# Attention output projection with zero-padded per-head operands, and the timing of the position-table cast

A Trainium2 kernel in raw Bass, reviewed for correctness before it was run.

## The reference

~~~python
import numpy as np
import jax
import jax.numpy as jnp
def _softmax(x, axis=-1):
    return jax.nn.softmax(x, axis=axis)
def _gelu(x):
    return jax.nn.gelu(x, approximate=True)
def _silu(x):
    return jax.nn.silu(x)
def _sigmoid(x):
    return jax.nn.sigmoid(x)
def _layernorm(x, axis=-1, eps=1e-05):
    m = jnp.mean(x, axis=axis, keepdims=True)
    v = jnp.var(x, axis=axis, keepdims=True)
    return (x - m) / jnp.sqrt(v + eps)
def _scatter_add(tgt, idx, src, axis=0):
    return tgt.at[idx].add(src)
def _segment_sum(src, seg, n):
    return jax.ops.segment_sum(src, seg, n)
kernel_name = 'mk_sandwich_d1_jaxref_r4_20619d'
def setup_inputs(seed: int=0):
    np.random.seed(seed)
    _w = jnp.asarray
    def _L0_attn_setup():
        import math
        import jax, jax.numpy as jnp
        import numpy as np
        B, S, D = (2, 512, 256)
        N_HEADS, D_KV = (16, 64)
        INNER = N_HEADS * D_KV
        NUM_BUCKETS = 32
        MAX_DISTANCE = 128
        def _relative_position_bucket(relative_position, num_buckets=NUM_BUCKETS, max_distance=MAX_DISTANCE):
            nb = num_buckets // 2
            rel_buckets = (relative_position > 0).astype(jnp.int32) * nb
            rp = jnp.abs(relative_position)
            max_exact = nb // 2
            is_small = rp < max_exact
            rp_safe = jnp.maximum(rp, 1)
            rp_if_large = max_exact + (jnp.log(rp_safe.astype(jnp.float32) / max_exact) / math.log(max_distance / max_exact) * (nb - max_exact)).astype(jnp.int32)
            rp_if_large = jnp.minimum(rp_if_large, nb - 1)
            return rel_buckets + jnp.where(is_small, rp, rp_if_large)
        def compute_bias(rel_bias, q_len, k_len):
            ctx = jnp.arange(q_len)[:, None]
            mem = jnp.arange(k_len)[None, :]
            buckets = _relative_position_bucket(mem - ctx)
            values = rel_bias[buckets]
            return jnp.transpose(values, (2, 0, 1))[None]
        key = jax.random.key(seed)
        ks = jax.random.split(key, 6)
        s = 1.0 / math.sqrt(D)
        return {'hidden_states': jax.random.normal(ks[0], (B, S, D), jnp.float32), 'wq': jax.random.normal(ks[1], (D, INNER), jnp.float32) * s, 'wk': jax.random.normal(ks[2], (D, INNER), jnp.float32) * s, 'wv': jax.random.normal(ks[3], (D, INNER), jnp.float32) * s, 'wo': jax.random.normal(ks[4], (INNER, D), jnp.float32) * s, 'rel_bias': jax.random.normal(ks[5], (NUM_BUCKETS, N_HEADS), jnp.float32) * 0.1}
    _L0_attn_in = _L0_attn_setup()
    def _L0_ffn_setup():
        import jax, jax.numpy as jnp
        import numpy as np
        NEG_INF = -1e+30
        K = 2
        key = jax.random.key(seed)
        ks = jax.random.split(key, 5)
        B, S, D, O, E = (8, 512, 256, 256, 8)
        scale = 1.0 / np.sqrt(D)
        return {'x': jax.random.normal(ks[0], (B, S, D), dtype=jnp.float32), 'gate_w': jax.random.normal(ks[1], (E, D), dtype=jnp.float32) * scale, 'gate_b': jnp.zeros((E,), dtype=jnp.float32), 'expert_w': jax.random.normal(ks[2], (E, O, D), dtype=jnp.float32) * scale, 'expert_b': jnp.zeros((E, O), dtype=jnp.float32)}
    _L0_ffn_in = _L0_ffn_setup()
    _d = {'L0_attn_hidden_states': _L0_attn_in['hidden_states'], 'L0_attn_wq': _L0_attn_in['wq'], 'L0_attn_wk': _L0_attn_in['wk'], 'L0_attn_wv': _L0_attn_in['wv'], 'L0_attn_wo': _L0_attn_in['wo'], 'L0_attn_rel_bias': _L0_attn_in['rel_bias'], 'L0_ffn_gate_w': _L0_ffn_in['gate_w'], 'L0_ffn_gate_b': _L0_ffn_in['gate_b'], 'L0_ffn_expert_w': _L0_ffn_in['expert_w'], 'L0_ffn_expert_b': _L0_ffn_in['expert_b']}
    _x0 = _d['L0_attn_hidden_states']
    _d['L0_attn_hidden_states'] = jax.random.normal(jax.random.fold_in(jax.random.key(seed), 1), (2, 2048, 256), dtype=_x0.dtype)
    del _x0
    return _d
def reference(L0_attn_hidden_states, L0_attn_wq, L0_attn_wk, L0_attn_wv, L0_attn_wo, L0_attn_rel_bias, L0_ffn_gate_w, L0_ffn_gate_b, L0_ffn_expert_w, L0_ffn_expert_b):
    def _L0_attn_ref(hidden_states, wq, wk, wv, wo, rel_bias):
        import math
        import jax, jax.numpy as jnp
        import numpy as np
        B, S, D = (2, 512, 256)
        N_HEADS, D_KV = (16, 64)
        INNER = N_HEADS * D_KV
        NUM_BUCKETS = 32
        MAX_DISTANCE = 128
        def _relative_position_bucket(relative_position, num_buckets=NUM_BUCKETS, max_distance=MAX_DISTANCE):
            nb = num_buckets // 2
            rel_buckets = (relative_position > 0).astype(jnp.int32) * nb
            rp = jnp.abs(relative_position)
            max_exact = nb // 2
            is_small = rp < max_exact
            rp_safe = jnp.maximum(rp, 1)
            rp_if_large = max_exact + (jnp.log(rp_safe.astype(jnp.float32) / max_exact) / math.log(max_distance / max_exact) * (nb - max_exact)).astype(jnp.int32)
            rp_if_large = jnp.minimum(rp_if_large, nb - 1)
            return rel_buckets + jnp.where(is_small, rp, rp_if_large)
        def compute_bias(rel_bias, q_len, k_len):
            ctx = jnp.arange(q_len)[:, None]
            mem = jnp.arange(k_len)[None, :]
            buckets = _relative_position_bucket(mem - ctx)
            values = rel_bias[buckets]
            return jnp.transpose(values, (2, 0, 1))[None]
        b, s, _ = hidden_states.shape
        def shape(x):
            return x.reshape(b, s, N_HEADS, D_KV).transpose(0, 2, 1, 3)
        q = shape(hidden_states @ wq)
        k = shape(hidden_states @ wk)
        v = shape(hidden_states @ wv)
        scores = jnp.einsum('bhqd,bhkd->bhqk', q, k)
        position_bias = compute_bias(rel_bias, s, s)
        scores = scores + position_bias
        attn = jax.nn.softmax(scores.astype(jnp.float32), axis=-1).astype(scores.dtype)
        out = jnp.einsum('bhqk,bhkd->bhqd', attn, v)
        out = out.transpose(0, 2, 1, 3).reshape(b, s, INNER)
        return out @ wo
    def _L0_ffn_ref(x, gate_w, gate_b, expert_w, expert_b):
        import jax, jax.numpy as jnp
        import numpy as np
        NEG_INF = -1e+30
        K = 2
        pooled = x.mean(axis=1)
        logits = pooled @ gate_w.T + gate_b
        topk_vals, _ = jax.lax.top_k(logits, K)
        min_topk = topk_vals[:, -1:]
        masked = jnp.where(logits < min_topk, -jnp.inf, logits)
        gates = jax.nn.softmax(masked, axis=-1)
        expert_out = jax.nn.gelu(jnp.einsum('bsd,eod->beso', x, expert_w) + expert_b[None, :, None, :], approximate=False)
        return jnp.einsum('be,beso->bso', gates, expert_out)
    x = L0_attn_hidden_states
    x = x + _layernorm(_L0_attn_ref(_layernorm(x, axis=-1), L0_attn_wq, L0_attn_wk, L0_attn_wv, L0_attn_wo, L0_attn_rel_bias), axis=-1)
    x = x + _layernorm(_L0_ffn_ref(_layernorm(x, axis=-1), L0_ffn_gate_w, L0_ffn_gate_b, L0_ffn_expert_w, L0_ffn_expert_b), axis=-1)
    return x
_drawn_inputs = setup_inputs
def setup_inputs(seed=0):
    import zlib
    import numpy as np
    out = dict(_drawn_inputs(seed))
    spreads = {'L0_ffn_gate_b': (0.0, 0.1), 'L0_ffn_expert_b': (0.0, 0.1)}
    factors = {'L0_attn_rel_bias': 3.224}
    for name, (base, spread) in spreads.items():
        noise = np.random.default_rng([zlib.crc32(name.encode()), seed]).standard_normal(out[name].shape)
        drawn = base * np.exp(spread * noise) if base else spread * noise
        out[name] = jnp.asarray(drawn.astype(out[name].dtype))
    for name, factor in factors.items():
        out[name] = (out[name] * factor).astype(out[name].dtype)
    return out
~~~

## The kernel before

This version failed with a data race:

~~~text
PsumBankConflict: PSUM bank conflict (core 0): PE WRITE(pm) and the earlier PE WRITE(pm) both use PSUM bank 7, partitions 0-31, and nothing orders them: the earlier instruction is PE instruction #323 and engine PE is only synchronized with PE instructions through #316. PSUM collision: two Tensor Engine matmuls from different row tiles (stationary operands at SBUF partitions 0 and 64, tiling mode 64x128) write the same PSUM bank quadrant (partitions 0-127 and 0-127) without ordering. The PE array runs different row tiles of one tiling mode concurrently; on trn2 this is NRT error 1004 (PSUM_COLLISION) at 4 or more fp32 columns per matmul and silently wrong sums at 1-2 columns. Order the two with a semaphore wait, or put them on different banks. (neuron-cc's scheduler fences such pairs, in a pass concourse does not run; Tile serializes the accesses to each PSUM bank.)
Prior Instruction I-1292 :  PE Matmult wait:S[set_pool]>=2 out=[dt.float32@pm_set:[[512, 128], [1, 256]]] in=[dt.float32@wo_p1_set:[[256, 64], [1, 256]], dt.float32@o_raw_set:[[512, 64], [1, 128]]] start_tensor_calc=True stop_tensor_calc=True tile_size=(64, 128) tile_position=(0, 0) 
Current Instruction I-1293 :  PE Matmult out=[dt.float32@pm_set+256:[[512, 128], [1, 256]]] in=[dt.float32@wo_p1_set+16384:[[256, 64], [1, 256]], dt.float32@o_raw_set+32768:[[512, 64], [1, 128]]] start_tensor_calc=True stop_tensor_calc=True tile_size=(64, 128) tile_position=(64, 0)  update:S[y_ready]++1
~~~

Parts that the change does not touch are left out, as marked.

~~~python
import numpy as np
import concourse.bass as bass
from concourse import mybir
from contextlib import ExitStack
B, S, D = 2, 2048, 256
H, DK = 16, 64
PAIRS = H // 2
BUCKETS = 32
E = 8
KT = D // 128
TT = S // 128
QC = 512
CHUNKS = S // QC
QT = QC // 128
BAND = 3 * 128
EPS = 1e-5
M_UNIT = 256.0
STEPS = B * CHUNKS * TT
BUCKET_FROM = [0, 1, 2, 3, 4, 5, 6, 7, 8, 12, 16, 23, 32, 46, 64, 91]
MAX_ROW = 96
W_UNIT = 64.0
def key_tiles(c):
    near = [j for j in range(QT * c - 1, QT * c + QT + 1) if 0 <= j < TT]
    return [j for j in range(TT) if j not in near] + near
def band_span(c, j):
    lo, hi = max(128 * (j - 1), QC * c), min(128 * (j + 2), QC * (c + 1))
    return (lo - QC * c, hi - QC * c, lo - 128 * (j - 1)) if lo < hi else None
def pre_span(i, kc):
    lo, hi = max(128 * (i - 1), 512 * kc), min(128 * (i + 2), 512 * (kc + 1))
    return (lo - 512 * kc, hi - 512 * kc, lo - 128 * (i - 1)) if lo < hi else None
PIECES = QT * 2 * 4
PER_STEP = 3
LAST_PRE = (PIECES - 1) // PER_STEP
POOL_SUMS = LAST_PRE + 1
PSUM_P = POOL_SUMS - 1
PSUM_V = TT - POOL_SUMS - 1
RING = 4
SLOTS = B * CHUNKS
FILLS = 3 * 4
G_ALL = SLOTS * PAIRS
FF = E * KT
LN_STEPS = 2 * TT + 7
JOBS = {0: ("proj", 0), 2: ("den", 0), 4: ("y", 0), 5: ("y", 1), 6: ("y", 2), 7: ("y", 3), 9: ("proj", 1), 11: ("proj", 2),
        12: ("max", 0), 14: ("proj", 3)}
TREE = 5
TREE_AT = [PIECES // 2 - 1, PIECES - 1]
# ... lines 47 to 57 left out
def pieces_of(s):
    return range(PER_STEP * s, min(PER_STEP * (s + 1), PIECES)) if s <= LAST_PRE else range(0)
def shape_tables():
    rp = np.arange(-255, 256)
    bucket = np.array([max(n for n in range(16) if BUCKET_FROM[n] <= abs(r)) + 16 * (r > 0) for r in rp])
    hot = (np.arange(BUCKETS)[:, None] == bucket[None, :]).astype(np.float32)
    onehot = np.zeros((BUCKETS, 2, 512), np.float32)
    onehot[:, 0, :511] = hot[:, ::-1]
    onehot[:, 1, :511] = hot
    rows = np.zeros((32, 3, TT), np.float32)
    r, j = np.arange(32)[:, None], np.arange(TT)[None, :]
    rows[:, 0] = j - r // 2 >= 2
    rows[:, 1] = j == r // 2
    rows[:, 2, 0] = np.arange(32) % 2 == 0
    rows[:, 2, 1] = np.arange(32) % 2 == 1
    return onehot, rows, np.eye(128, dtype=np.float32)
def layer(nc, x, w_pairs, wo, rel_bias, gate_wT, gate_b, expert_wT, expert_bT, onehot, rows, eye, out, w_scratch, t_scratch):
    f32, f16 = mybir.dt.float32, mybir.dt.float16
    ACT, ALU, AX = mybir.ActivationFunctionType, mybir.AluOpType, mybir.AxisListType
    ctx = ExitStack()
    with ctx:
        def sb(name, shape, dt):
            return ctx.enter_context(nc.sbuf_tensor(name, shape, dt))
        def pb(name, shape, dt):
            return ctx.enter_context(nc.psum_tensor(name, shape, dt))
        def sem(name):
            return ctx.enter_context(nc.semaphore(name))
        xh = sb("xh", [128, KT, B * S], f16)
        xl = sb("xl", [128, KT, B * S], f16)
        y = sb("y", [128, B * TT, D], f32)
        qk = sb("qk", [128, 16 * S], f16)
        v = sb("v", [128, B, TT, 128], f32)
        prob = sb("prob", [128, RING, 2, QC], f32)
        accv = sb("accv", [128, 2, QC], f32)
        accp = sb("accp", [128, 2, QC], f32)
        o_raw = sb("o_raw", [128, QC], f32)
        rden = sb("rden", [128, 2, QT], f32)
        s16 = sb("s16", [128, 2, S], f16)
        mhead = sb("mhead", [128, 2], f32)
        t1 = sb("t1", [128, 2, BAND], f32)
        t2f = sb("t2f", [128, 2, BAND], f32)
        t2 = sb("t2", [128, 2, BAND], f16)
        w3 = sb("w3", [128, 3, KT, 128], f32)
        wh = sb("wh", [128, 3, KT, 128], f16)
        wl = sb("wl", [128, 3, KT, 128], f16)
        wo_p = [sb(f"wo_p{n}", [128, D], f32) for n in range(2)]
        ident = sb("ident", [128, 128], f32)
        ident16 = sb("ident16", [128, 128], f16)
        ones = sb("ones", [128, 128], f32)
        mpart = sb("mpart", [128, QT, 4], f32)
        mcol = sb("mcol", [128, 2 * QT], f32)
        mrow = sb("mrow", [2 * QT, 128], f16)
        rowc = sb("rowc", [96, 3, TT], f32)
        far = sb("far", [96, 6, H], f32)
        far16 = sb("far16", [96, H], f16)
        farv = sb("farv", [96, H + 2], f32)
        rb = sb("rb", [BUCKETS, 3, H], f32)
        stats = sb("stats", [128, TT, 6], f32)
        mv = sb("mv", [128, TT, 2], f32)
        var = sb("var", [128, TT], f32)
        std = sb("std", [128, TT], f32)
        rstd = sb("rstd", [128, TT], f32)
        newton = sb("newton", [128, TT], f32)
        psums = sb("psums", [128, KT, TT // 4], f32)
        pooled = sb("pooled", [128, KT], f32)
        gwT = sb("gwT", [128, KT, E], f32)
        eb = sb("eb", [128, FF], f32)
        g1 = sb("g1", [1, 8, E], f32)
        gate = sb("gate", [128, E], f32)
        def area(n, lo=0, hi=128):
            return qk[lo:hi, 2 * S * n:2 * S * (n + 1)]
# ... lines 129 to 147 left out
        pre = pb("pre", [128, 2, 512], f32)
        po = pb("po", [128, 512], f32)
        pm = pb("pm", [128, 512], f32)
        consts_in = sem("consts_in")
        rel_in = sem("rel_in")
# ... lines 153 to 185 left out
        pv_done = sem("pv_done")
        o_out = sem("o_out")
        sum_v = sem("sum_v")
        sum_p = sem("sum_p")
# ... lines 190 to 218 left out
        NBAND = sum(band_span(c, j) is not None for c in range(CHUNKS) for j in range(TT)) * B
        GROUPS = TT // 4
# ... lines 221 to 226 left out
        def sums_before(i, n, pool):
            g, s = divmod(n, TT)
            if pool:
                return (i * SLOTS + g + 1) * PSUM_P + max(s, 1)
            return (i * SLOTS + g + 1) * PSUM_V + max(s - POOL_SUMS, 1)
        @block.sync
        def _(sp):
# ... lines 234 to 249 left out
            for n in range(2):
                for to, heads in ((0, H), (H, 2)):
                    src = w_scratch[:, n, 127:127 + BAND]
                    src = bass.AP(src.tensor, src.offset, [[1024, heads], [-1, 128], [1, BAND]])
                    sp.dma_start(t_scratch[n, to:to + heads, :, :], src).then_inc(tables_out, 16)
            sp.wait_ge(tables_out, 64)
# ... lines 256 to 267 left out
            with sp.Fori(0, PAIRS) as i:
# ... lines 269 to 275 left out
                sp.dma_start(t2f[:, :, :], t_scratch[1, bass.ds(2 * i + 2, 2), :, :].rearrange("h p u -> p h u")).then_inc(t2_in, 16)
                for g in range(SLOTS):
                    if g < 2:
                        sp.wait_ge(y_ready, (i * SLOTS + g) * QT + 1)
                        sp.dma_start(wo_p[g][:, :], wo[bass.ds(i * 128, 128), :]).then_inc(wo_in[g], 16)
                    if g % CHUNKS == 2:
                        duplicates(i * B + g // CHUNKS + 1, 1 - g // CHUNKS)
                    max_in(i * SLOTS + g + 1, (g + 1) % SLOTS)
            sp.wait_ge(y_ready, QT * G_ALL + 1)
            sp.wait_ge(exp_done, STEPS * PAIRS + 3)
# ... lines 286 to 299 left out
        def _(pool):
            nc.gpsimd.memset(ones[:, :], 1.0).then_inc(set_pool, 1)
            nc.gpsimd.memset(wo_p[1][:, :], 0.0).then_inc(set_pool, 1)
            nc.gpsimd.memset(accp[:, :, :], 1.0).then_inc(sum_p, PSUM_P)
            with pool.Fori(0, PAIRS) as i:
                for n in range(STEPS):
                    g, s, _ = step_of(n)
                    G = i * SLOTS + g
                    if 1 <= s < POOL_SUMS:
# ... lines 309 to 315 left out
                        nc.gpsimd.tensor_tensor(accp[:, :, :], a, d, ALU.add).then_inc(sum_p, 1)
        @block.tensor
        def _(pe):
            def transposes(k):
                for g in range(GROUPS):
# ... lines 321 to 325 left out
                    for a in range(KT):
                        for t in range(4):
                            last = nc.tensor.transpose(st[:, 2 * (g % 2) + a, 128 * t:128 * t + 128],
                                                       xn[:, g % 2, D * t + 128 * a:D * t + 128 * a + 128], ident[:, :])
                    last.then_inc(tr_ready, 1)
            def project(b, f, bank):
                if f < 8:
                    cols = slice(S * b + QC * (f % 4), S * b + QC * (f % 4) + QC)
                    terms = [(w[:, f // 4, k, :], t[:, k, cols]) for k in range(KT) for w, t in ((wh, xh), (wl, xh), (wh, xl))]
                    for n, (w, t) in enumerate(terms):
                        last = nc.tensor.matmul(bank, w, t, start=(n == 0), stop=(n == len(terms) - 1))
                else:
                    for t in range(4):
                        at = S * b + 128 * (4 * (f - 8) + t)
                        terms = [(t_[:, k, at:at + 128], w[:, 2, k, :]) for k in range(KT) for w, t_ in ((wh, xh), (wl, xh), (wh, xl))]
                        for n, (t_, w) in enumerate(terms):
                            last = nc.tensor.matmul(bank[:, 128 * t:128 * t + 128], t_, w, start=(n == 0), stop=(n == len(terms) - 1))
                last.then_inc(fill, 1)
            def scores_wait(i, n):
                g, s, j = step_of(n)
                b, c = divmod(g, CHUNKS)
                G = i * SLOTS + n // TT
                if s == 0:
                    pe.wait_ge(m_in, (G + 1) * 16)
                    if c == 0:
                        P = i * B + n // (CHUNKS * TT)
                        pe.wait_ge(q_dup, P * 16 + 16)
                        pe.wait_ge(k_dup, P * 16 + 16)
                        pe.wait_ge(lo_v, P * 16 + 16)
                pe.wait_ge(exp_done, i * STEPS + n + 1)
            def scores_head(n, h):
                g, s, j = step_of(n)
                b, c = divmod(g, CHUNKS)
                if True:
                    o = st[:, 2 * (n % 2) + h, :]
                    nc.tensor.matmul(o, k1[b][0:MAX_ROW + 1, h, 128 * j:128 * j + 128], q1[b][0:MAX_ROW + 1, c, h, :],
                                     start=True, stop=False)
                    last = nc.tensor.matmul(o, k2[b][:, h, 128 * j:128 * j + 128], q2[b][:, c, h, :], start=False, stop=True)
                if h == 1:
                    last.then_inc(st_ready, 1)
            def piece(G, g, u):
                b, c = divmod(g, CHUNKS)
                t, kc, h = piece_of(u)
                pe.wait_ge(copied if h else pre_used, G * PIECES // 2 + u // 2 + 1)
                o = pre[:, u % 2, :]
                span = pre_span(QT * c + t, kc)
                last = nc.tensor.matmul(o, q1[b][0:MAX_ROW, c, h, 128 * t:128 * t + 128],
                                        k1[b][0:MAX_ROW, h, 512 * kc:512 * kc + 512], start=True, stop=span is None)
                if span:
                    lo, hi, at = span
                    last = nc.tensor.matmul(o[:, lo:hi], ident16[:, :], t2[:, h, at:at + hi - lo], start=False, stop=True)
                last.then_inc(pre_ready, 1)
            def maxima(G):
                pe.wait_ge(m_col, 3 * G + 3)
                nc.tensor.transpose(pm[0:2 * QT, 0:128], mcol[:, :], ident[:, :]).then_inc(m_tr, 1)
            def values(i, n):
                g, s, j = step_of(n)
                pe.wait_ge(exp_done, i * STEPS + n + 3)
                if s == 0:
                    pe.wait_ge(o_out, i * SLOTS + g + 1)
                    if g % CHUNKS == 0:
                        pe.wait_ge(v_a, (i * B + g // CHUNKS) * 4 + 4)
                for h in range(2):
                    last = nc.tensor.matmul(po[64 * h:64 * h + 64, :], v[:, g // CHUNKS, j, 64 * h:64 * h + 64],
                                            prob[:, n % RING, h, :], start=(s == 0), stop=(s == TT - 1))
                last.then_inc(pv_done, 1)
            def denominators(G):
                pe.wait_ge(joined, G + 1)
                for h in range(2):
                    for t in range(QT):
                        last = nc.tensor.matmul(pm[:, QT * h + t:QT * h + t + 1], accv[:, h, 128 * t:128 * t + 128], ones[:, 0:1],
                                                start=True, stop=True)
                last.then_inc(den_ready, 1)
            def output(G, t, w, loads):
                if t == 0:
                    pe.wait_ge(o_out, G + 1)
                    if w == 1:
                        pe.wait_ge(set_pool, 2)
                    if loads is not None:
                        pe.wait_ge(wo_in[w], 16 * loads)
                for h in range(2):
                    last = nc.tensor.matmul(pm[:, D * h:D * h + D], o_raw[64 * h:64 * h + 64, 128 * t:128 * t + 128],
                                            wo_p[w][64 * h:64 * h + 64, :], start=True, stop=True)
                last.then_inc(y_ready, 1)
            def bank_left(i, g, job):
                s, kind, n = job
                G = i * SLOTS + g
                if kind == "den":
                    pe.wait_ge(den_out, G + 1)
                elif kind == "y":
                    pe.wait_ge(y_add, (G * QT + n + 1) * 2 + 2)
                elif kind == "max":
                    pe.wait_ge(m_row, G + 2)
                elif n < 8:
                    pe.wait_ge(lo_v, (i * B + g // CHUNKS + 1) * 16 + 2 * n + 2)
                else:
                    pe.wait_ge(v_a, (i * B + g // CHUNKS + 1) * 4 + n - 7)
            pe.nop().then_inc(pv_done, RING)
            pe.nop().then_inc(y_ready, 1)
            pe.wait_ge(consts_in, 16 * 6)
            pe.wait_ge(set_v, 1)
            for n in range(2):
                nc.tensor.matmul(pre[0:H, n, :], rb[:, 2, :], hot[:, n, :], start=True, stop=True).then_inc(dist_ready, 1)
            for b in range(B):
                transposes(b)
            pe.wait_ge(w_hi, 1)
            pe.wait_ge(w_lo, 1)
            pe.wait_ge(xh_a, B * KT * GROUPS)
            pe.wait_ge(xl_v, B * KT * GROUPS)
            for f in range(FILLS):
                if f >= 4:
                    if f < 12:
                        pe.wait_ge(lo_v, 2 * min(f - 3, 8))
                project(0, f, st[:, f % 4, :])
            pe.wait_ge(far_set, 2)
            pe.wait_ge(t2_cast, 1)
            pe.wait_ge(dist_out, 2)
            for u in range(PIECES):
# ... lines 444 to 450 left out
            with pe.Fori(0, PAIRS) as i:
                before = (SLOTS - 1, jobs_of(SLOTS - 1)[-1])
                for n in range(STEPS):
                    g, s, _ = step_of(n)
                    G = i * SLOTS + g
                    scores_wait(i, n + 1)
                    us = list(pieces_of(s))
                    if s == 0 and g % CHUNKS == CHUNKS - 1:
                        pe.wait_ge(far_set, (i * B + g // CHUNKS + 1) * 2 + 2)
                        pe.wait_ge(hi_a, (i * B + g // CHUNKS + 1) * 16 + 16)
                        if g == SLOTS - 1:
                            pe.wait_ge(t2_cast, i + 2)
                    for h in range(2):
                        scores_head(n + 1, h)
                        if us:
                            piece(G + 1, (g + 1) % SLOTS, us.pop(0))
                    values(i, n)
                    for u in us:
                        piece(G + 1, (g + 1) % SLOTS, u)
                    for at, kind, k in jobs_of(g):
                        if at != s:
# ... lines 472 to 477 left out
                        if kind == "proj":
                            if k == 0 and g == CHUNKS:
                                pe.wait_ge(w_hi, i + 2)
                                pe.wait_ge(w_lo, i + 2)
                            project(1 - g // CHUNKS, k, pm[:, :])
                        elif kind == "den":
                            denominators(G)
# ... lines 485 to 497 left out
            def back(b, t):
# ... lines 499 to 502 left out
                for a in range(4):
                    for k in range(KT):
                        last = nc.tensor.transpose(pre[:, a // 2, D * (a % 2) + 128 * k:D * (a % 2) + 128 * k + 128],
                                                   accf[t % 2][:, k, 128 * a:128 * a + 128], ident[:, :])
                last.then_inc(ft_ready, 1)
            for b in range(B):
                if b:
# ... lines 510 to 512 left out
                for k in range(KT):
                    last = nc.tensor.matmul(pm[0:1, 0:E], pooled[:, k:k + 1], gwT[:, k, :], start=(k == 0), stop=(k == KT - 1))
                last.then_inc(g_log, 1)
                pe.wait_ge(gv, b * 11 + 11)
                nc.tensor.matmul(pm[:, 0:E], ones[0:1, :], g1[0:1, 7, :], start=True, stop=True).then_inc(g_bc, 1)
                pe.wait_ge(ew_hi, 1)
                pe.wait_ge(ew_lo, 1)
                pe.wait_ge(xh_a, (B + b + 1) * KT * GROUPS)
                pe.wait_ge(xl_v, (B + b + 1) * KT * GROUPS)
                for t in range(CHUNKS):
                    for m in range(FF):
                        n = (b * CHUNKS + t) * FF + m
                        if n >= 4:
                            pe.wait_ge(gelu_done, n - 3)
                        cols = slice(S * b + QC * t, S * b + QC * t + QC)
                        terms = [(w[:, k, 128 * m:128 * m + 128], a[:, k, cols]) for k in range(KT)
                                 for w, a in ((ewh, xh), (ewl, xh), (ewh, xl))]
                        for r, (w, a) in enumerate(terms):
                            last = nc.tensor.matmul(st[:, n % 4, :], w, a, start=(r == 0), stop=(r == len(terms) - 1))
                        last.then_inc(ff_ready, 1)
                    if t:
                        back(b, t - 1)
                back(b, CHUNKS - 1)
        @block.scalar
        def _(act):
# ... lines 538 to 540 left out
            def high_tokens(k):
                for g in range(GROUPS):
                    act.wait_ge(tr_ready, k * GROUPS + g + 1)
                    for a in range(KT):
                        at = S * (k % B) + 512 * g
                        act.activation(xh[:, a, at:at + 512], st[:, 2 * (g % 2) + a, :], ACT.Copy,
                                       accum_out=psums[:, a, g:g + 1]).then_inc(xh_a, 1)
            def split_weights(k):
                act.wait_ge(w_in, 16 * (k + 1))
                nc.scalar.activation(wh[:, :, :, :], w3[:, :, :, :], ACT.Copy, scale=W_UNIT).then_inc(w_hi, 1)
            def high(b, f, bank, P):
                act.wait_ge(fill, P * FILLS + f + 1)
                if f < 8:
                    t = f % 4
                    for h in range(2):
                        dst = q1[b][0:64, t, h, :] if f < 4 else k1[b][0:64, h, QC * t:QC * t + QC]
                        nc.scalar.activation(dst, bank[64 * h:64 * h + 64, :], ACT.Copy, scale=1.0 / W_UNIT).then_inc(hi_a, 1)
                else:
                    nc.scalar.activation(v[:, b, 4 * (f - 8):4 * (f - 8) + 4, :].rearrange("p t d -> p (t d)"), bank,
                                         ACT.Copy, scale=1.0 / W_UNIT).then_inc(v_a, 1)
            def cast_table(k):
                act.wait_ge(t2_in, 16 * (k + 1))
                nc.scalar.activation(t2[:, :, :], t2f[:, :, :], ACT.Copy).then_inc(t2_cast, 1)
            def copy_piece(G, u):
                t, kc, _ = piece_of(u)
                act.wait_ge(pre_ready, G * PIECES + u + 1)
                if t % 2 == 0 and kc == 0:
                    act.wait_ge(tree, (2 * G + t // 2 + 1) * TREE)
                nc.scalar.activation(s16[:, t % 2, 512 * kc:512 * kc + 512], pre[:, 1, :], ACT.Copy,
                                     scale=1.0 / M_UNIT).then_inc(copied, 1)
            def max_row(G):
                act.wait_ge(m_tr, G + 1)
                nc.scalar.activation(mrow[:, :], pm[0:2 * QT, 0:128], ACT.Copy, scale=-1.0 / M_UNIT).then_inc(m_row, 1)
            def probs(i, n, bands):
                g, s, _ = step_of(n)
                if band_of(n):
                    bands += 1
                    act.wait_ge(band_in, i * NBAND + bands + 1)
                else:
                    act.wait_ge(st_ready, i * STEPS + n + 1)
                act.wait_ge(pv_done, i * STEPS + n + 1)
                was = n - RING
                pool = was % TT < POOL_SUMS
                act.wait_ge(sum_p if pool else sum_v, sums_before(i, was, pool))
                nc.scalar.activation(prob[:, n % RING, :, :], st[:, 2 * (n % 2):2 * (n % 2) + 2, :], ACT.Exp).then_inc(exp_done, 1)
                return bands
            def out_of_psum(i, g):
                act.wait_ge(pv_done, i * STEPS + (g + 1) * TT + RING)
                act.wait_ge(y_ready, (i * SLOTS + g + 1) * QT + 1)
                nc.scalar.activation(o_raw[:, :], po[:, :], ACT.Copy).then_inc(o_out, 1)
            act.wait_ge(dist_ready, 2)
            for n in range(2):
                nc.scalar.activation(by_dist[:, n, :], pre[0:H, n, :], ACT.Copy).then_inc(dist_out, 1)
            split_weights(0)
            for b in range(B):
                ln_sqrt(b)
                high_tokens(b)
            for f in range(FILLS):
                high(0, f, st[:, f % 4, :], 0)
                if f == 7:
                    cast_table(0)
            act.nop().then_inc(copied, 1)
            for u in range(1, PIECES, 2):
                copy_piece(0, u)
            max_row(0)
            act.nop().then_inc(exp_done, 2)
            act.wait_ge(scratch_out, 16)
            probs(0, 0, 0)
            with act.Fori(0, PAIRS) as i:
                bands = 0
                for n in range(STEPS):
                    g, s, _ = step_of(n)
                    G = i * SLOTS + g
                    bands = probs(i, n + 1, bands)
                    for u in pieces_of(s):
                        if u % 2:
                            copy_piece(G + 1, u)
                    if s == TT - 1:
                        out_of_psum(i, g)
                    if s == 0 and g == CHUNKS - 1:
                        split_weights(i + 1)
                    if s == 0 and g == SLOTS - 1:
                        cast_table(i + 1)
                    for at, kind, k in jobs_of(g):
                        if at == s:
                            if kind == "proj":
                                high(1 - g // CHUNKS, k, pm[:, :], i * B + g // CHUNKS + 1)
                            elif kind == "max":
                                max_row(G + 1)
            act.wait_ge(ew_in, 16)
            nc.scalar.activation(ewh, ewf, ACT.Copy, scale=W_UNIT).then_inc(ew_hi, 1)
            for b in range(B):
                ln_sqrt(B + 3 * b)
                ln_sqrt(B + 3 * b + 1)
                high_tokens(B + b)
                act.wait_ge(gv, b * 11 + 6)
                nc.scalar.activation(g1[0:1, 5, :], g1[0:1, 1, :], ACT.Exp, bias=g1[0:1, 4, 0:1]).then_inc(g_exp, 1)
                if b == 0:
                    act.wait_ge(ew_lo, 1)
                for m in range(CHUNKS * FF):
                    n = b * CHUNKS * FF + m
                    act.wait_ge(ff_ready, n + 1)
                    if n >= 8:
                        act.wait_ge(ff_acc, n - 7)
                    nc.scalar.activation(ge[:, n % 8, :], st[:, n % 4, :], ACT.Gelu, bias=eb[:, m % FF:m % FF + 1],
                                         scale=1.0 / W_UNIT).then_inc(gelu_done, 1)
                ln_sqrt(B + 3 * b + 2)
        @block.vector
        def _(dve):
            def statistics(k, src, b):
                base = k * LN_STEPS
                for t in range(TT):
                    nc.vector.bn_stats(stats[:, t, :], src[:, TT * b + t, :]).then_inc(lnv, 1)
                dve.wait_ge(lnv, base + TT)
                for t in range(TT):
                    nc.vector.bn_aggr(mv[:, t, :], stats[:, t, :]).then_inc(lnv, 1)
                dve.wait_ge(lnv, base + 2 * TT)
# ... lines 658 to 676 left out
            def normalise(k, ln, src, b):
                for g in range(GROUPS):
                    if k * GROUPS + g >= 2:
                        dve.wait_ge(tr_ready, k * GROUPS + g - 1)
                    for t in range(4):
                        a = 4 * g + t
                        last = nc.vector.tensor_scalar(xn[:, g % 2, D * t:D * t + D], src[:, TT * b + a, :], mv[:, a, 0:1],
                                                       rstd[:, a:a + 1], ALU.subtract, ALU.mult)
                    last.then_inc(xn_ready, 1)
                    if g:
                        low_tokens(k, g - 1)
# ... lines 688 to 692 left out
            def residual(ln, r, b):
                for t in range(TT):
                    a = TT * b + t
                    last = nc.vector.tensor_scalar(y[:, a, :], y[:, a, :], mv[:, t, 0:1], rstd[:, t:t + 1], ALU.subtract, ALU.mult)
                last.then_inc(lnv, 1)
                dve.wait_ge(lnv, ln * LN_STEPS + 2 * TT + 6)
                dve.wait_ge(xr_in[b], 16)
# ... lines 700 to 713 left out
            def low(b, f, bank, P):
                t = f % 4
                for h in range(2):
                    dve.wait_ge(hi_a, P * 16 + 2 * f + h + 1)
                    hi = q1[b][0:64, t, h, :] if f < 4 else k1[b][0:64, h, QC * t:QC * t + QC]
                    lo = q2[b][64:128, t, h, :] if f < 4 else k2[b][0:64, h, QC * t:QC * t + QC]
                    nc.vector.scalar_tensor_tensor(lo, bank[64 * h:64 * h + 64, :], 1.0 / W_UNIT, hi,
                                                   ALU.mult, ALU.subtract).then_inc(lo_v, 1)
# ... lines 722 to 752 left out
            def add_probs(i, n):
                g, s, _ = step_of(n)
                k = s - POOL_SUMS
                G = i * SLOTS + g
# ... lines 757 to 770 left out
            def invert(G):
                dve.wait_ge(den_ready, G + 1)
                nc.vector.reciprocal(rden[:, :, :].rearrange("p h t -> p (h t)"), pm[:, 0:2 * QT]).then_inc(den_out, 1)
                dve.wait_ge(den_out, G + 1)
            def add_output(G, g, t):
                at = ((g - 1) % SLOTS) * QT + t
                dve.wait_ge(y_ready, G * QT + t + 2)
                for h in range(2):
                    nc.vector.scalar_tensor_tensor(y[:, at, :], pm[:, D * h:D * h + D], rden[:, h, t:t + 1], y[:, at, :],
                                                   ALU.mult, ALU.add).then_inc(y_add, 1)
                    dve.wait_ge(y_add, (G * QT + t) * 2 + h + 3)
            dve.wait_ge(rel_in, 64)
            dve.wait_ge(consts_in, 16 * 6)
            nc.vector.tensor_tensor(rb[:, 2, :], rb[:, 0, :], rb[:, 1, :], ALU.subtract).then_inc(set_v, 1)
            nc.vector.tensor_tensor(far[64:96, 2, :], far[64:96, 0, :], far[64:96, 1, :], ALU.subtract).then_inc(set_v, 1)
            dve.wait_ge(set_v, 2)
            nc.vector.tensor_copy(far16[64:96, :], far[64:96, 2, :]).then_inc(set_v, 1)
            dve.wait_ge(set_v, 3)
            nc.vector.tensor_copy(far[64:96, 3, :], far16[64:96, :]).then_inc(set_v, 1)
            dve.wait_ge(set_v, 4)
            nc.vector.tensor_tensor(far[64:96, 4, :], far[64:96, 2, :], far[64:96, 3, :], ALU.subtract).then_inc(set_v, 1)
            dve.wait_ge(set_v, 5)
            nc.vector.tensor_scalar(far[64:96, 5, :], far[64:96, 3, :], rowc[64:96, 2, 0:1], None, ALU.mult).then_inc(set_v, 1)
            dve.wait_ge(set_v, 6)
            for to, heads in ((0, H), (H, 2)):
                nc.vector.scalar_tensor_tensor(farv[64:96, to:to + heads], far[64:96, 4, 0:heads], rowc[64:96, 2, 1:2],
                                               far[64:96, 5, 0:heads], ALU.mult, ALU.add).then_inc(set_v, 1)
            nc.vector.tensor_copy(ident16[:, :], ident[:, :]).then_inc(set_v, 1)
            low_weights(0)
            for b in range(B):
                dve.wait_ge(x_in[b], 16)
                statistics(b, y, b)
                normalise(b, b, y, b)
            for b in range(B):
                for h in range(2):
                    nc.vector.tensor_copy(k1[b][64:96, h, :].rearrange("p (t q) -> p t q", q=128),
                                          rowc[64:96, 0, :].unsqueeze(2).broadcast_to((32, TT, 128))).then_inc(set_v, 1)
                nc.vector.memset(k1[b][MAX_ROW:MAX_ROW + 1, :, :], M_UNIT).then_inc(set_v, 1)
            dve.wait_ge(set_v, 9 + 6)
            far_rows(0, 0)
            for f in range(8):
                low(0, f, st[:, f % 4, :], 0)
            dve.wait_ge(lnv, B * LN_STEPS)
            nc.vector.memset(y[:, :, :], 0.0).then_inc(y_zero, 1)
            dve.wait_ge(y_zero, 1)
            nc.vector.memset(accv[:, :, :], 1.0).then_inc(sum_v, PSUM_V)
            nc.vector.memset(o_raw[:, :], 0.0).then_inc(o_out, 1)
            dve.nop().then_inc(y_add, 2)
            dve.nop().then_inc(pre_used, 1)
            dve.nop().then_inc(tree, TREE)
            dve.nop().then_inc(band_in, 1)
            for u in range(PIECES):
                piece_max(0, u)
                if u in TREE_AT:
                    tree_max(0, TREE_AT.index(u))
            with dve.Fori(0, PAIRS) as i:
                bands = 0
                for n in range(STEPS):
                    g, s, _ = step_of(n)
                    G = i * SLOTS + g
                    bands = band(i, n + 1, bands)
                    for u in pieces_of(s):
                        piece_max(G + 1, u)
                        if u in TREE_AT:
                            tree_max(G + 1, TREE_AT.index(u))
                    if s:
                        add_probs(i, n - 1)
                    elif g:
                        add_probs(i, n - 1)
                    if s == TT - 1 and g == SLOTS - 1:
                        add_probs(i, n)
                    if s == 1:
                        join(G)
                    if s == 0 and g == CHUNKS - 1:
                        low_weights(i + 1)
                    for at, kind, k in jobs_of(g):
                        if at == s:
                            if kind == "proj":
                                if k == 0:
                                    dve.wait_ge(fill, (i * B + g // CHUNKS + 1) * FILLS + 1)
                                    far_rows(2 * i + 2 * (g // CHUNKS), 1 - g // CHUNKS)
                                if k < 8:
                                    low(1 - g // CHUNKS, k, pm[:, :], i * B + g // CHUNKS + 1)
                            elif kind == "den":
                                invert(G)
# ... lines 856 to 864 left out
            for b in range(B):
# ... lines 866 to 872 left out
                dve.wait_ge(g_log, b + 1)
                nc.vector.scalar_tensor_tensor(g1[0:1, 1, :], pm[0:1, 0:E], 1.0 / S, g1[0:1, 0, :], ALU.mult, ALU.add).then_inc(gv, 1)
                dve.wait_ge(gv, b * 11 + 3)
                nc.vector.tensor_copy(g1[0:1, 3, :], g1[0:1, 1, :]).then_inc(gv, 1)
# ... lines 877 to 889 left out
                dve.wait_ge(g_bc, b + 1)
                nc.vector.tensor_copy(gate[:, :], pm[:, 0:E]).then_inc(gate_set, 1)
                dve.wait_ge(gate_set, b + 1)
                def ft_copy(t):
# ... lines 894 to 896 left out
                for m in range(CHUNKS * FF):
# ... lines 898 to 904 left out
                    else:
                        if b * CHUNKS + t >= 2:
                            dve.wait_ge(ft_ready, b * CHUNKS + t - 1)
                        nc.vector.tensor_scalar(accf[t % 2][:, o, :], ge[:, n % 8, :], gate[:, e:e + 1], None, ALU.mult).then_inc(ff_acc, 1)
                    if t and m % FF == FF - 1:
                        ft_copy(t - 1)
                ft_copy(CHUNKS - 1)
# ... lines 912 to 914 left out
def kernel(L0_attn_hidden_states, L0_attn_wq, L0_attn_wk, L0_attn_wv, L0_attn_wo, L0_attn_rel_bias,
# ... lines 916 to 931 left out
    aps = [nc.dram_tensor(n, a.shape, mybir.dt.from_np(a.dtype), kind="ExternalInput").ap() for n, a in arrays.items()]
    out = nc.dram_tensor("out", (B, S, D), mybir.dt.float32, kind="ExternalOutput").ap()
    tables = nc.dram_tensor("t_scratch", (2, H + 2, 128, BAND), mybir.dt.float32, kind="Internal").ap()
    scratch = nc.dram_tensor("w_scratch", (H, 2, 512), mybir.dt.float32, kind="Internal").ap()
# ... lines 936 to 939 left out
~~~

## The change

The output projection of a head pair should use full 128-row matmuls, so that both heads' products can share one PSUM bank without running as two row tiles. `o_raw` gets one plane per head; each plane holds that head's 64 rows and zeros in the other 64, so multiplying by the whole `wo_p` tile gives that head's term alone. The copy out of `po` becomes two ScalarE copies, and the `o_out` counts are doubled to match. The fp16 cast of the next pair's position table moves into the slot before the one that first needs it.

~~~diff
--- before.py
+++ after.py
@@ -89,9 +89,9 @@
         v = sb("v", [128, B, TT, 128], f32)
         prob = sb("prob", [128, RING, 2, QC], f32)
         accv = sb("accv", [128, 2, QC], f32)
         accp = sb("accp", [128, 2, QC], f32)
-        o_raw = sb("o_raw", [128, QC], f32)
+        o_raw = sb("o_raw", [128, 2, QC], f32)
         rden = sb("rden", [128, 2, QT], f32)
         s16 = sb("s16", [128, 2, S], f16)
         mhead = sb("mhead", [128, 2], f32)
         t1 = sb("t1", [128, 2, BAND], f32)
@@ -381,9 +381,9 @@
             def values(i, n):
                 g, s, j = step_of(n)
                 pe.wait_ge(exp_done, i * STEPS + n + 3)
                 if s == 0:
-                    pe.wait_ge(o_out, i * SLOTS + g + 1)
+                    pe.wait_ge(o_out, 2 * (i * SLOTS + g) + 2)
                     if g % CHUNKS == 0:
                         pe.wait_ge(v_a, (i * B + g // CHUNKS) * 4 + 4)
                 for h in range(2):
                     last = nc.tensor.matmul(po[64 * h:64 * h + 64, :], v[:, g // CHUNKS, j, 64 * h:64 * h + 64],
@@ -397,16 +397,16 @@
                                                 start=True, stop=True)
                 last.then_inc(den_ready, 1)
             def output(G, t, w, loads):
                 if t == 0:
-                    pe.wait_ge(o_out, G + 1)
+                    pe.wait_ge(o_out, 2 * G + 2)
                     if w == 1:
                         pe.wait_ge(set_pool, 2)
                     if loads is not None:
                         pe.wait_ge(wo_in[w], 16 * loads)
                 for h in range(2):
-                    last = nc.tensor.matmul(pm[:, D * h:D * h + D], o_raw[64 * h:64 * h + 64, 128 * t:128 * t + 128],
-                                            wo_p[w][64 * h:64 * h + 64, :], start=True, stop=True)
+                    last = nc.tensor.matmul(pm[:, D * h:D * h + D], o_raw[:, h, 128 * t:128 * t + 128], wo_p[w][:, :],
+                                            start=True, stop=True)
                 last.then_inc(y_ready, 1)
             def bank_left(i, g, job):
                 s, kind, n = job
                 G = i * SLOTS + g
@@ -586,9 +586,10 @@
                 return bands
             def out_of_psum(i, g):
                 act.wait_ge(pv_done, i * STEPS + (g + 1) * TT + RING)
                 act.wait_ge(y_ready, (i * SLOTS + g + 1) * QT + 1)
-                nc.scalar.activation(o_raw[:, :], po[:, :], ACT.Copy).then_inc(o_out, 1)
+                for h in range(2):
+                    nc.scalar.activation(o_raw[64 * h:64 * h + 64, h, :], po[64 * h:64 * h + 64, :], ACT.Copy).then_inc(o_out, 1)
             act.wait_ge(dist_ready, 2)
             for n in range(2):
                 nc.scalar.activation(by_dist[:, n, :], pre[0:H, n, :], ACT.Copy).then_inc(dist_out, 1)
             split_weights(0)
@@ -618,9 +619,9 @@
                     if s == TT - 1:
                         out_of_psum(i, g)
                     if s == 0 and g == CHUNKS - 1:
                         split_weights(i + 1)
-                    if s == 0 and g == SLOTS - 1:
+                    if s == LAST_PRE + 3 and g == SLOTS - 2:
                         cast_table(i + 1)
                     for at, kind, k in jobs_of(g):
                         if at == s:
                             if kind == "proj":
@@ -813,9 +814,9 @@
             dve.wait_ge(lnv, B * LN_STEPS)
             nc.vector.memset(y[:, :, :], 0.0).then_inc(y_zero, 1)
             dve.wait_ge(y_zero, 1)
             nc.vector.memset(accv[:, :, :], 1.0).then_inc(sum_v, PSUM_V)
-            nc.vector.memset(o_raw[:, :], 0.0).then_inc(o_out, 1)
+            nc.vector.memset(o_raw[:, :, :], 0.0).then_inc(o_out, 2)
             dve.nop().then_inc(y_add, 2)
             dve.nop().then_inc(pre_used, 1)
             dve.nop().then_inc(tree, TREE)
             dve.nop().then_inc(band_in, 1)
~~~

## The check

The check is the build for the chip, then a run in the instruction-level simulator with its race detector on. The run must end, and the outputs must be finite and agree with the reference within bounds. The ways it can end:

A. it passes
B. a data race: two accesses to the same memory (SBUF, PSUM or DRAM) that nothing orders, a PSUM bank conflict among them
C. a semaphore race: a wait that different increments can meet, or an increment or clear that is not ordered with a wait and can change what the wait sees
D. deadlock or hang: instructions wait on each other for ever, whether the build finds the cycle, the simulator stops, or the run times out
E. NaN or inf turns up in an output or on the way
F. wrong values: finite, but they differ from the reference by more than the check allows
G. a read of memory that was never written or still holds another tile's data, or an access out of bounds
H. the build refuses the kernel: no space, an operand or instruction that the hardware rules do not allow, or a check of the builder such as low-precision accumulation
I. the chip stops the program with an error

## The review, before the run

**The old conflict.** `output` now contracts `o_raw[:, h, ...]` with `wo_p[w][:, :]`, so both matmuls have K=128 and the same row tile. The two `start=True` groups share bank 7, but neither accumulates. Clearing written-bits leaves the first group's data, as the PSUM page of the Trainium skill states. `denominators` already uses this pattern. The only other short-K loop matmuls use 96 or 97 rows, which do not fit a 64-row tile.

**Zero padding.** `memset(o_raw[:, :, :], 0.0)` covers both planes. ScalarE later writes only `o_raw[64 * h:64 * h + 64, h, :]`, so the other halves stay zero. `wo_p[1]` is zeroed by Pool before its first use, behind `set_pool` >= 2. No NaN meets a zero.

**o_out counts.** The memset gives 2 and each slot adds 2.
- `values` at slot G waits for 2G+2, which means both copies of slot G-1 are done.
- `output(G)` needs the same copies and waits for the same count.
- The last output, at G=64, needs 130, and 2 + 2·64 = 130.
- ScalarE cannot increment before the memset does. Its first copy waits for `pv_done`, and `values(0, 0)` waits for `o_out` >= 2.

**o_raw and po reuse.** The copies wait for `y_ready` >= (G+1)·4+1, so all four outputs of the slot have read `o_raw`. They wait for `pv_done` through step 16 of the slot. The next `start=True` into `po` waits for both copies.

**Cast move.** LAST_PRE is 31 // 3 = 10, so the cast runs at s=13 of slot 6.
- The old place could not work. PE waited for `t2_cast` before `scores_head(n+1)`, and ScalarE reached the cast only after `probs(i, n+1)`, which needs those scores.
- At s=13 the last PE read of `t2` for this pair is piece 31 at s=10. ScalarE has already waited for it in `copy_piece(G + 1, 31)`.
- The new table is first read at slot 7, s=0, behind `t2_cast` >= i+2. The prelude plus i+1 casts give exactly i+2.
- `t2_in` comes from the DMA at the head of SP's trip i. Heads 16 and 17 exist in `t_scratch` for the last trip.

**Similar cycles.**
- The slot 3 and slot 7 waits on `hi_a` and `far_set` are met by projections in slots 0 and 1 of the same half.
- `split_weights(i+1)` runs at slot 3 and is needed at slot 4.
- The maximum for the next slot finishes at s=12 and is needed at s=15.
- The third piece of a trip waits on the first, which DVE or ScalarE can consume because the scores for n+1 are already out.

No loop found.

**pm sharing.** DVE `low` waits for `hi_a` per half, so ScalarE and DVE read different quadrants. `bank_left` waits for the last reader of each job kind.

**Space.** The visible SBUF tensors take about 201.9 kB per partition before and 204.0 kB after, against about 213.0 kB usable. `qk` is exactly eight areas for q1, q2, k1 and k2. `accf` and `ge` match the shapes of `accv`/`accp` and `prob`, so the unshown lines are probably views. PSUM stays at 4+2+1+1 = 8 banks.

**Layout and numerics.** Index 127-p+u gives rel = u-128-p for `t2` and its negative for `t1`, as the spans expect. Tiles two or more apart lie beyond distance 91, so one far value suffices. `rden` is applied per head, and `add_output` targets slot g-1. Slot 0 adds zero.

**Least trusted.** The failed run stopped around s=4 of slot 0. The in-loop `band` steps, `out_of_psum`, later pairs and the FFN tail have not been exercised by it, and parts of them are not shown. The visible counts and orderings close there too.

Chances: A 0.62, B 0.11, C 0.03, D 0.08, E 0.02, F 0.08, G 0.02, H 0.03, I 0.01.

Forecast: A

## The result

The version passed the check.

## Why

**The pm bank.** The run before the change failed on two matmuls in bank 7, with stationary operands at SBUF partitions 0 and 64 in tiling mode 64x128. `output` now passes `o_raw[:, h, 128 * t:128 * t + 128]` and `wo_p[w][:, :]`, both over 128 partitions. Each matmul then fills all rows of the array, so there are no two row tiles to run side by side.

Both matmuls keep `start=True` in one bank. That is harmless: they write disjoint columns, neither accumulates, and clearing the written-bits leaves the data (the Trainium skill, PSUM page).

**The padding.** The full contraction is right only if the other head's rows are exact zeros. `nc.vector.memset(o_raw[:, :, :], 0.0)` clears both planes, and ScalarE writes only `o_raw[64 * h:64 * h + 64, h, :]`. Copying all 128 rows into each plane would have summed both heads under one head's `rden`, giving finite wrong values. Clearing only one plane would have left unwritten bytes in the contraction.

**The o_out counts.** The memset adds 2 and each slot adds 2. Before slot G's copies the count is therefore 2 + 2G, which is what `values` and `output` wait for.
- With the old `i * SLOTS + g + 1`, `values` at slot 1, s=0 would wait for 2, which the memset alone meets. Its `exp_done` wait covers an exponential that ScalarE issues before slot 0's copies, so its `start=True` matmuls into `po` would not be ordered after those copies.
- With a memset increment of 1, PE would stop at `values(0, 0)` for 2. ScalarE adds to `o_out` only after `pv_done` reaches 16 + RING = 20, and 16 of those come from `values`. That is a hang.

**Reuse of o_raw and po.** The copies wait for `(i * SLOTS + g + 1) * QT + 1` on `y_ready`: the initial nop plus four outputs for every slot through this one. All reads of the old planes are over by then. The next slot's `start=True` into `po` waits for both copies.

**The cast.** In the old code, PE at slot 7, s=0 reaches `pe.wait_ge(t2_cast, i + 2)` before `scores_head(n + 1, h)`. ScalarE in the same trip reaches `probs(i, n + 1, bands)`, which needs those scores, before `cast_table(i + 1)`. PE would wait for the cast and ScalarE for the scores. This cycle follows from the code. It was not run, because the earlier run failed first.

The new place is s = 10 + 3 = 13 of slot 6. ScalarE has already passed `copy_piece(G + 1, 31)` at s=10, whose wait on `pre_ready` covers every piece up to the last of slot 7; those with a span are the reads of the old `t2`. The next read is at slot 7, s=0, behind i + 2 casts: one before the loop and i + 1 inside it. A cast before s=10 would need its own order against PE's remaining reads of `t2`.

**What is not settled.** No run shows the zero padding without the moved cast, or the moved cast without the padding. The pass covers the left-out lines as a whole, but the printed code does not show why each of them holds.

## On a chip

The Trainium skill's "ScalarE: Activation LUTs" page gives a measured `exp` error of up to 165 ULP on trn2, and this kernel uses `Exp` and `Gelu`. No chip run is shown, so agreement within bounds and freedom from status 1004 there are not run.

## The review in hindsight

The forecast was right. The deciding step was to check both halves of the change. "both matmuls have K=128 and the same row tile" closed the reported conflict, and the paragraph on the cast found a separate waiting cycle in the old placement that the earlier run had not reached. The `o_out` arithmetic, "130, and 2 + 2·64 = 130", then closed the count over all 64 slots instead of only the first.

One statement is given without its working: "The failed run stopped around s=4 of slot 0." The tool message shows a `set_pool` wait and `o_raw` at column 0, which point to an output with t=0 and w=1. The review shows no count for the slot, but a rough count of PE matmuls and transposes up to s=4 of slot 0, with the left-out lines estimated, comes near #323. The review's list of code not yet exercised rests on this statement.

## What to carry to other kernels

When two short matmuls share a PSUM bank, check the start partitions of their stationary operands: different row tiles can collide even on disjoint columns. If the cure is zero padding to full depth, check that every padded half is cleared before its first read, that no later write reaches it, and that the rows it multiplies are finite. When one producing instruction becomes two that each keep the old increment, check that every wait and the initial credit are doubled, and check both the first and the last trip. A run that stops at one fault says nothing about the code after it, so read on for waiting cycles there.
